# Decoder layer with self-attention, cross-attention and a top-two mixture of experts

A Trainium2 kernel in Tile, and a series of changes to it. Each change is traced through the code, then its result is given.

For each of four batches the kernel runs the attention sublayers out of SBUF pools, with TensorE writing PSUM tiles of tags such as `big` and `one`, ScalarE and VectorE draining them, and GpSimd working on SBUF tiles. The routing part then picks two experts per token, ranks the tokens by expert, and gives each choice a slot in the DRAM tensor `scratch`, which `send` fills by indirect scatters. A loop over 72 tiles of 128 slots runs `fetch`, `hidden` and `down` as a software pipeline, and `down` scatters each weighted expert output into the DRAM tensor `result`, adding to the rows stored there, which for three of the batches hold the shared-expert output. The rows are loaded back, normalised and written to the output. Tile derives the semaphores and slot waits from the tiles that each instruction reads and writes, except between members of a declared no-dependency group.

## The inputs

The reference program's inputs, by name, type and shape:

~~~text
x: float32 [4, 1024, 256]
ctx_1024: float32 [4, 154, 256]
fside_BxSxS2_0: float32 [4, 1024, 154]
L0_attn_cons_vec: float32 [16]
L0_attn_Wq: float32 [256, 256]
L0_attn_bq: float32 [256]
L0_attn_Wk: float32 [256, 256]
L0_attn_bk: float32 [256]
L0_attn_Wv: float32 [256, 256]
L0_attn_bv: float32 [256]
L0_attn_cg_W: float32 [256, 16]
L0_attn_cg_b: float32 [16]
L0_attn_am_W: float32 [16, 16]
L0_attn_am_b: float32 [16]
L0_attn_ca_Win: float32 [256, 768]
L0_attn_ca_bin: float32 [768]
L0_attn_ca_Wout: float32 [256, 256]
L0_attn_ca_bout: float32 [256]
L0_attn_mc_Win: float32 [256, 768]
L0_attn_mc_bin: float32 [768]
L0_attn_mc_Wout: float32 [256, 256]
L0_attn_mc_bout: float32 [256]
L0_attn_Wo: float32 [256, 256]
L0_attn_bo: float32 [256]
L0_xattn_Wq: float32 [256, 256]
L0_xattn_bq: float32 [256]
L0_xattn_Wk: float32 [256, 256]
L0_xattn_bk: float32 [256]
L0_xattn_Wv: float32 [256, 256]
L0_xattn_bv: float32 [256]
L0_xattn_Wo: float32 [256, 256]
L0_xattn_bo: float32 [256]
L0_xattn_distance_scaling: float32 []
L0_ffn_gate_w: float32 [256, 8]
L0_ffn_w_gate: float32 [8, 256, 512]
L0_ffn_w_up: float32 [8, 256, 512]
L0_ffn_w_down: float32 [8, 512, 256]
L0_ffn_ws_gate: float32 [256, 512]
L0_ffn_ws_up: float32 [256, 512]
L0_ffn_ws_down: float32 [512, 256]
~~~

## The kernel

This version passes the check below. Parts that the changes do not touch are left out, as marked.

~~~python
from contextlib import ExitStack
import concourse.bass as bass
import concourse.tile as tile
from concourse import mybir
from concourse.masks import make_identity, make_upper_triangular
from concourse._compat import with_exitstack
F32 = mybir.dt.float32
I32 = mybir.dt.int32
U32 = mybir.dt.uint32
AF = mybir.ActivationFunctionType
ALU = mybir.AluOpType
AX = mybir.AxisListType
PSUM = bass.MemoryType.PSUM
P = 128
B, S, H = 4, 1024, 256
S2 = 154
HK = S2 // 2
NT = S // P
NC2 = H // P
NH, HD = 16, 16
EXB = 10
QW = 256
NG = NH // 4
MH, MD = 4, 64
MR = 31
VW = HD + 1
VP = NH * VW + 16
NE, D = 8, 512
NF = D // P
WE = 3 * NC2 * D
RW = H + 2
TILES = 72
CAUSAL_W = 0.7
META_W = (0.9 - 0.8) / 0.2 * 0.3
LN_EPS = 1e-5
def run(gen):
    for _ in gen:
        pass
@with_exitstack
def decoder_layer(ctx: ExitStack, tc: tile.TileContext, a, out):
    nc = tc.nc
    ctx.enter_context(nc.allow_non_contiguous_dma(reason="bias columns"))
    const = ctx.enter_context(tc.tile_pool(name="const", bufs=1))
    ypool = ctx.enter_context(tc.tile_pool(name="y", bufs=1))
    pbig = ctx.enter_context(tc.tile_pool(name="pbig", bufs=2, space=PSUM))
    pone = ctx.enter_context(tc.tile_pool(name="pone", bufs=3, space=PSUM))
    pacc = ctx.enter_context(tc.tile_pool(name="pacc", bufs=1, space=PSUM))
    def big():
        return pbig.tile([P, 2, 512], F32, tag="big", name="big")
    def small():
        return pone.tile([P, 512], F32, tag="one", name="one")
    def acc():
        return pacc.tile([P, 512], F32, tag="acc", name="acc")
    def flat(t):
        return t.rearrange("p a b -> p (a b)")
    xd = a["x"].rearrange("b (t p) d -> b p t d", p=P)
    od = out.rearrange("b (t p) d -> b p t d", p=P)
    ys = []
    def load_y(b):
        ys.append(ypool.tile([P, NT, H], F32, tag="y", name=f"y{b}", bufs=2))
        nc.sync.dma_start(ys[b], xd[b])
    load_y(0)
    ident = const.tile([P, P], F32, name="ident")
    make_identity(nc, ident)
    eps_t = const.tile([P, 1], F32, name="eps_t")
    nc.vector.memset(eps_t, LN_EPS)
    tiny_t = const.tile([P, 1], F32, name="tiny_t")
    nc.vector.memset(tiny_t, 1e-9)
    zero_t = const.tile([P, 1], F32, name="zero_t")
    nc.gpsimd.memset(zero_t, 0.0)
    prob = const.tile([P, B * NT, NE], F32, name="prob")
    gw = const.tile([P, NC2, NE], F32, name="gw")
    dram = ctx.enter_context(tc.tile_pool(name="dram", bufs=1, space=bass.MemoryType.DRAM))
    scratch = dram.tile([TILES * P, RW], F32, name="scratch")
    kept = [dram.tile([S, H], F32, name=f"kept{b}") for b in range(B - 2)]
    result = dram.tile([B * S + TILES * P, H], F32, name="result")
    def rows(b):
        return result[b * S : (b + 1) * S, :].rearrange("(t p) d -> p t d", p=P)
    def iota(dst, pattern, base, per_partition):
        nc.gpsimd.iota(
            dst,
            pattern=pattern,
            base=base,
            channel_multiplier=per_partition,
            allow_small_or_imprecise_dtypes=True,
        )
    def ln_stats(y, t, mv, work):
        st = work.tile([P, nc.vector.BN_STATS_DIM], F32, tag="bnst", name="bnst", bufs=3)
        nc.vector.bn_stats(st, y[:, t, :])
        nc.vector.bn_aggr(mv[:, t, :], st)
    def ln_rstd(mv, work, lo, hi):
        n = hi - lo
        rstd = work.tile([P, NT], F32, tag="rstd", name="rstd", bufs=2)
        nc.scalar.activation(rstd[:, :n], mv[:, lo:hi, 1], AF.Sqrt, bias=eps_t)
        nc.vector.reciprocal(rstd[:, :n], rstd[:, :n])
        return rstd
    def ln_apply(y, t, mv, rstd, i):
        nc.vector.tensor_scalar(
            y[:, t, :], y[:, t, :], mv[:, t, 0:1], rstd[:, i : i + 1], ALU.subtract, ALU.mult
        )
    def transpose_tokens(dst, y, only=None):
        for c in range(NC2) if only is None else (only,):
            ps = big()
            for t in range(NT):
                nc.tensor.transpose(
                    ps[:, t // 4, (t % 4) * P : (t % 4 + 1) * P], y[:, t, c * P : (c + 1) * P], ident
                )
            nc.scalar.copy(dst[:, c, :], flat(ps))
    with tc.tile_pool(name="wA", bufs=1) as wA, tc.tile_pool(name="work", bufs=2) as work:
        def load_plain(name, src, n):
            t = wA.tile([P, src.shape[0] // P, n], F32, tag=name, name=name)
            nc.sync.dma_start(t, src.rearrange("(c p) n -> p c n", p=P))
            return t
        def load_head_cols(name, src):
            st = work.tile([P, NC2, H], F32, tag="ex", name="stage", bufs=EXB)
            nc.sync.dma_start(st, src.rearrange("(c p) n -> p c n", p=P))
            t = wA.tile([P, NC2, NH, 32], F32, tag=name, name=name)
            nc.gpsimd.memset(t, 0.0)
            for c in range(NC2):
                nc.gpsimd.tensor_copy(
                    t[:, c, :, 0:HD], st[:, c, :].rearrange("p (h d) -> p h d", d=HD)
                )
            return t.rearrange("p c h w -> p c (h w)")
        def load_head_bias(name, src):
            t = wA.tile([P, NG], F32, tag=name, name=name)
            nc.vector.memset(t, 0.0)
            v = src.rearrange("(g j d) -> j d g", j=4, d=HD)
            for j in range(4):
                nc.sync.dma_start(t[32 * j : 32 * j + HD, :], v[j])
            return t
        def load_cols(name, src):
            t = wA.tile([P, src.shape[0] // P], F32, tag=name, name=name)
            nc.sync.dma_start(t, src.rearrange("(c p) -> p c", p=P))
            return t
        def load_bcast(name, src):
            t = wA.tile([P, H], F32, tag=name, name=name)
            nc.sync.dma_start(t, src.unsqueeze(0).to_broadcast([P, H]))
            return t
        pads = work.tile([P, 2, S], F32, tag="ctok", name="pads", bufs=1)
        nc.vector.memset(pads[:, 0, :], 0.0)
        idv = ident.rearrange("p (j w) -> p j w", w=HD)
        last_of = const.tile([P, 1], F32, name="last_of")
        nc.vector.reduce_sum(last_of, idv[:, :, HD - 1], axis=AX.X)
        nc.vector.tensor_scalar(pads[:, 1, :], pads[:, 0, :], last_of, None, ALU.subtract)
        qkd = [dram.tile([NG * P, S], F32, name=n) for n in ("q_rows", "k_rows")]
        def rows_of(i, half, lo):
            return qkd[i].rearrange("(t h w) s -> t h w s", t=NC2, w=32)[half, :, lo : lo + HD, :]
        mxcol = []
        for i in range(2):
            m = wA.tile([P, 2, 4, 32], F32, name=f"mxcol_{i}")
            nc.gpsimd.memset(m, 0.0)
            mxcol.append(m)
        wq = load_plain("wq", a["L0_attn_Wq"], H)
        bq = load_cols("bq", a["L0_attn_bq"])
        cgs = work.tile([P, NC2, NH], F32, tag="cgs", name="cgs", bufs=1)
        nc.sync.dma_start(cgs, a["L0_attn_cg_W"].rearrange("(c p) h -> p c h", p=P))
        cgw = wA.tile([P, NC2, NH, HD], F32, tag="cgw", name="cgw")
        for c in range(NC2):
            nc.gpsimd.tensor_copy(cgw[:, c], cgs[:, c, :].unsqueeze(2).to_broadcast([P, NH, HD]))
        cgw = cgw.rearrange("p c h w -> p c (h w)")
        am = work.tile([18, NH], F32, tag="am", name="am", bufs=1)
        nc.sync.dma_start(am[0:16, :], a["L0_attn_am_W"])
        nc.sync.dma_start(am[16:17, :], a["L0_attn_am_b"].unsqueeze(0))
        nc.sync.dma_start(am[17:18, :], a["L0_attn_cg_b"].unsqueeze(0))
        amr = work.tile([18, NH, HD], F32, tag="ex", name="amr", bufs=EXB)
        nc.vector.tensor_copy(amr, am.unsqueeze(2).to_broadcast([18, NH, HD]))
        amr = amr.rearrange("p h w -> p (h w)")
        cons = work.tile([18, 1], F32, tag="cons", name="cons", bufs=1)
        nc.vector.memset(cons, 1.0)
        nc.sync.dma_start(cons[0:16, :], a["L0_attn_cons_vec"].unsqueeze(1))
        cgb = wA.tile([P, NC2], F32, tag="cgb", name="cgb")
        ps = small()
        for g in range(NC2):
            nc.tensor.matmul(
                ps[:, g : g + 1], amr[:, g * P : (g + 1) * P], cons, start=True, stop=True
            )
        nc.vector.tensor_scalar(cgb, ps[:, 0:NC2], 0.5, None, ALU.mult)
        wk = load_plain("wk", a["L0_attn_Wk"], H)
        bk = load_cols("bk", a["L0_attn_bk"])
        wv = load_plain("wv", a["L0_attn_Wv"], H)
        bv = load_bcast("bv", a["L0_attn_bv"])
        for i in range(2):
            for half in range(NC2):
                nc.sync.dma_start(rows_of(i, half, HD), pads[:, i, :])
        def load_mha(k, w_out):
            win = load_plain(k + "win", a[f"L0_attn_{k}_Win"], 3 * H)
            bin_ = a[f"L0_attn_{k}_bin"]
            mbq = load_cols(k + "bq", bin_[0:H])
            mbk = load_cols(k + "bk", bin_[H : 2 * H])
            mbv = load_bcast(k + "bv", bin_[2 * H : 3 * H])
            wout = load_plain(k + "wout", a[f"L0_attn_{k}_Wout"], H)
            bout = load_cols(k + "bout", a[f"L0_attn_{k}_bout"])
            nc.vector.tensor_scalar(bout, bout, w_out, None, ALU.mult)
            return win, mbq, mbk, mbv, wout, bout
        ca = load_mha("ca", CAUSAL_W)
        bo = load_bcast("bo", a["L0_attn_bo"])
        def ex_tile(shape, name):
            return work.tile(shape, F32, tag="ex", name=name, bufs=EXB)
        def biased(out, ps, bias, low):
            nc.vector.tensor_tensor_reduce(
                out=out,
                in0=ps,
                in1=bias,
                scale=-1.0,
                scalar=3.0e38,
                op0=ALU.add,
                op1=ALU.min,
                accum_out=low,
            )
        def qk_tile(name):
            return work.tile([P, S], F32, tag="qk", name=name, bufs=6)
        def project(w, lo, xT):
            ps = big()
            for tb in range(2):
                for c in range(NC2):
                    nc.tensor.matmul(
                        ps[:, tb, :],
                        w[:, c, lo : lo + P],
                        xT[:, c, tb * 512 : (tb + 1) * 512],
                        start=(c == 0),
                        stop=(c == NC2 - 1),
                    )
            return ps
        def values(xT, w, lo, bias, v, heads, d, pad):
            for t in range(NT):
                ps = small()
# ... lines 227 to 242 left out
        class Clock:
            def __init__(self):
                self.now, self.due = 0, []
            def later(self, n, fn):
                self.due.append((self.now + n, fn))
            def step(self):
                self.now += 1
                ready = [f for at, f in self.due if at <= self.now]
                self.due = [(at, f) for at, f in self.due if at > self.now]
                for f in ready:
                    f()
            def finish(self):
                while self.due:
                    self.step()
        def maxima_rows(mx, q):
            n = mx.shape[1]
            ps = small()
            for t in range(n):
                nc.tensor.transpose(
                    ps[:, t * P : (t + 1) * P], mx[:, t].rearrange("p j w -> p (j w)"), ident
                )
            nc.vector.tensor_tensor(q, ps[:, 0 : n * P], q, ALU.add)
        def divide(avs, g, t0, n, ctok):
# ... lines 266 to 269 left out
            rs = work.tile([P, 4, 4], F32, tag="rs", name="rs")
# ... lines 271 to 278 left out
            )
        def to_features(ctok, dst, scale):
            for c in range(NC2):
                for half in range(2):
# ... lines 283 to 293 left out
        class Self:
            def __init__(self, xT, v, ctok):
                self.xT, self.v, self.ctok = xT, v, ctok
                self.clock = Clock()
                self.st = [{} for _ in range(NG)]
# ... lines 299 to 318 left out
            def load(self, g):
                for i, n in enumerate("qk"):
                    t = self.st[g][n] = qk_tile(n)
                    nc.sync.dma_start(t, qkd[i][g * P : (g + 1) * P, :])
            def maxima(self, n):
# ... lines 324 to 327 left out
                if s == 0:
                    st["mxp", part] = work.tile([P, 2, 2, 4], F32, tag="mxp", name="mxp")
# ... lines 330 to 342 left out
                if s == 7:
                    mx = mxcol[u % 2]
                    def rows():
                        nc.vector.tensor_tensor(
                            mx[:, :, :, MR], mxp[:, :, 0, :], mxp[:, :, 1, :], ALU.max
                        )
                        maxima_rows(mx, st["q"][:, part * QW : (part + 1) * QW])
                    self.clock.later(2, rows)
            def exponentials(self, n, alone):
# ... lines 352 to 380 left out
                if s in (3, 7):
                    def product():
# ... lines 383 to 394 left out
                        avs = work.tile([P, QW], F32, tag="avq", name="avq", bufs=3)
# ... lines 396 to 419 left out
        def mha_units(qk, v, weight, cx):
# ... lines 421 to 437 left out
            def exponentials(u, pss):
                t = u % NT
                if t % 4 == 0:
                    sums[u // 4] = work.tile([P, 4, 2], F32, tag="sums", name="sums", bufs=3)
                sm = sums[u // 4]
                nmx = work.tile([P, 2], F32, tag="nmx", name="nmx", bufs=3)
# ... lines 444 to 471 left out
            def product(u):
# ... lines 473 to 487 left out
                if t % 4 == 3:
                    avs = work.tile([P, 512], F32, tag="avs", name="avs")
                    nc.scalar.copy(avs, av)
                    sm = sums[u // 4]
                    rs = work.tile([P, 4, 2], F32, tag="rs2", name="rs2")
                    nc.vector.reciprocal(rs, sm)
                    rb = work.tile([P, 4, 2, MD], F32, tag="rb", name="rb", bufs=1)
# ... lines 495 to 518 left out
        def out_features(w, cx, c):
            ps = big()
            for tb in range(2):
                for pair in range(2):
                    nc.tensor.matmul(
                        ps[:, tb, :],
                        w[4][:, pair, c * P : (c + 1) * P],
                        cx[:, pair, tb * 512 : (tb + 1) * 512],
                        start=(pair == 0),
                        stop=(pair == 1),
                    )
            return ps
        class Cross:
            def __init__(self, xT, kx, vx, bias, ctok):
                self.xT, self.kx, self.vx, self.ctok = xT, kx, vx, ctok
                self.bias = bias
                self.clock = Clock()
                self.q, self.ex, self.pt = {}, {}, {}
            def project_q(self, g):
                q = self.q[g] = qk_tile("xq")
                qs = project(xwq, g * P, self.xT)
                nc.vector.tensor_scalar(
                    q, flat(qs), xbq[:, g : g + 1], HD**-0.5, ALU.add, ALU.mult
                )
            def scores(self, n):
# ... lines 544 to 558 left out
                mx = work.tile([P, 4], F32, tag="xmx", name="xmx", bufs=3)
# ... lines 560 to 594 left out
            def product(self, n):
# ... lines 596 to 608 left out
                avs = work.tile([P, QW], F32, tag="avq", name="avx", bufs=3)
                nc.scalar.copy(avs, av[:, 0:QW])
                self.clock.later(2, lambda: divide(avs, g, 2 * tp, 2, self.ctok))
        def close_sublayer(y, product):
            mv = work.tile([P, NT, nc.vector.BN_AGGR_DIM], F32, tag="mv", name="mv")
# ... lines 614 to 623 left out
            for t in range(NT):
                ln_apply(y, t, mv, rstd, t)
                if t % 2 == 1:
                    yield
        def add_bias(y, bias):
            for t in range(NT):
                nc.gpsimd.tensor_tensor(y[:, t, :], y[:, t, :], bias, ALU.add)
        lead = 12
        begun = {}
        def begin(b):
            y = ys[b]
            xT = work.tile([P, NC2, S], F32, tag="xT", name="xT", bufs=1)
# ... lines 636 to 638 left out
            v16 = work.tile([P, NT, VP], F32, tag="v16", name="v16", bufs=1)
# ... lines 640 to 645 left out
            v64 = work.tile([P, NT, H], F32, tag="v64", name="v64", bufs=1)
# ... lines 647 to 654 left out
        def end(b, cx4):
            y = ys[b]
            def cross_out(ps, tok):
                for c in range(NC2):
                    nc.tensor.matmul(
                        ps, cx4[:, c, tok], xwo[:, c, :], start=(c == 0), stop=(c == NC2 - 1)
                    )
            yield from close_sublayer(y, cross_out)
            x2T = work.tile([P, NC2, S], F32, tag="cm", name="x2T", bufs=1)
# ... lines 664 to 696 left out
        nds = wA.tile([P, 1], F32, tag="nds", name="nds")
        nc.sync.dma_start(nds, a["ds"].to_broadcast([P, 1]))
        nds2 = work.tile([P, 1], F32, tag="nds2", name="nds2", bufs=1)
# ... lines 700 to 702 left out
        for b in range(B):
            y = ys[b]
            bias = work.tile([P, NT, S2], F32, tag="bias", name="bias", bufs=1)
            nc.sync.dma_start(bias, a["fside_BxSxS2_0"][b].rearrange("(t p) k -> p t k", p=P))
            cn = work.tile([HK, 2, H], F32, tag="cn", name="cn", bufs=1)
            nc.sync.dma_start(cn, a["ctx_1024"][b].rearrange("(c p) d -> p c d", p=HK))
            sa, xT, v64 = begun[b]
            sa.ctok = ctok = work.tile([P, NT, H], F32, tag="ctok", name="ctok", bufs=1)
# ... lines 711 to 714 left out
            for n in range(total):
# ... lines 716 to 723 left out
                if g == 3 and s == 20:
# ... lines 725 to 729 left out
                    cx2 = work.tile([P, NC2, S], F32, tag="cx", name="cx2", bufs=1)
# ... lines 731 to 733 left out
                if b == 0 and n == 40:
                    empty = work.tile([P, RW], F32, tag="rb", name="empty", bufs=1)
# ... lines 736 to 743 left out
            cm = work.tile([P, NC2, S], F32, tag="cm", name="cm", bufs=1)
# ... lines 745 to 752 left out
            v64m = work.tile([P, NT, H], F32, tag="v64", name="v64m", bufs=1)
            cx3 = work.tile([P, NC2, S], F32, tag="cx", name="cx3", bufs=1)
# ... lines 755 to 765 left out
            for c in range(NC2):
                nc.gpsimd.tensor_scalar(
                    cm[:, c, :], cm[:, c, :], 1.0 - META_W, mc[5][:, c : c + 1], ALU.mult, ALU.add
                )
            ahead = begin(b + 1) if b + 1 < B else iter(())
            for c in range(NC2):
                ps = out_features(mc, cx3, c)
                nc.vector.tensor_tensor(cm[:, c, :], flat(ps), cm[:, c, :], ALU.add)
                next(ahead, None)
            def self_out(ps, tok):
                for c in range(NC2):
                    nc.tensor.matmul(
                        ps, cm[:, c, tok], wo[:, c, :], start=(c == 0), stop=(c == NC2 - 1)
                    )
            for _ in close_sublayer(y, self_out):
                next(ahead, None)
            cT = work.tile([P, NC2, S2], F32, tag="cT", name="cT", bufs=1)
            ps = big()
            for c in range(NC2):
                for k in range(2):
# ... lines 786 to 789 left out
                    )
            nc.scalar.copy(cT, ps[:, :, 0:S2])
            kx = work.tile([P, NG, S2], F32, tag="kx", name="kx", bufs=1)
            ps = big()
# ... lines 794 to 802 left out
            for g in range(NG):
                nc.scalar.activation(
                    kx[:, g, :],
                    ps[:, g // 2, (g % 2) * S2 : (g % 2 + 1) * S2],
                    AF.Identity,
                    bias=xbk[:, g : g + 1],
                )
            vx = work.tile([HK, 2, VP], F32, tag="vx", name="vx", bufs=1)
            nc.gpsimd.memset(vx, 1.0)
            for k in range(2):
                ps = small()
# ... lines 814 to 826 left out
                )
            bf = bias.rearrange("p t k -> p (t k)")
            nc.scalar.activation(bf, bf, AF.Ln, bias=tiny_t)
            nc.vector.tensor_scalar(bf, bf, nds, None, ALU.mult)
            x1T = work.tile([P, NC2, S], F32, tag="cm", name="x1T", bufs=1)
            transpose_tokens(x1T, y)
            add_bias(y, xbo)
            xtok = work.tile([P, NT, H], F32, tag="ctok", name="xtok", bufs=1)
            xa = Cross(x1T, kx, vx, bias, xtok)
            xa.project_q(0)
            total = 4 * 8
            for n in range(total + 4):
                if n < total:
                    xa.scores(n)
                    if n % 8 == 3 and n // 8 < NG - 1:
                        xa.project_q(n // 8 + 1)
                if 2 <= n < total + 2:
                    xa.flip(n - 2)
                if n >= 4 and n % 2 == 1:
                    xa.product(n - 4)
                next(ahead, None)
                xa.clock.step()
            xa.clock.finish()
            cx4 = work.tile([P, NC2, S], F32, tag="cx", name="cx4", bufs=1)
            run(to_features(xtok, cx4, 1.0))
# ... lines 852 to 855 left out
    NTT = B * NT
    xp = ctx.enter_context(tc.tile_pool(name="route", bufs=1))
    fw = ctx.enter_context(tc.tile_pool(name="ffn", bufs=2))
    wctx = ctx.enter_context(ExitStack())
    wpool = wctx.enter_context(tc.tile_pool(name="wexp", bufs=1))
    for b in range(B - 2):
        ys[b] = xp.tile([P, NT, H], F32, name=f"y{b}again")
        nc.sync.dma_start(ys[b], kept[b].rearrange("(t p) d -> p t d", p=P))
    shw = fw.tile([P, WE], F32, tag="shw", name="shw", bufs=1)
    wall = wpool.tile([P, NE * WE], F32, name="wall")
    def load_weights(dst, sg, su, sd):
        for src, lo, n in ((sg, 0, NC2), (su, NC2 * D, NC2), (sd, 2 * NC2 * D, NF)):
            w = src.shape[-1]
            nc.sync.dma_start(
                dst[:, lo : lo + n * w].rearrange("p (c f) -> p c f", c=n),
                src.rearrange("(c p) f -> p c f", p=P),
            )
# ... lines 873 to 880 left out
    def rt(name, shape, dt=F32):
        return xp.tile(shape, dt, tag=name, name=name)
    def last(t):
        return t.unsqueeze(2).to_broadcast([P, NTT, NE])
    def k1(name, shape=(P, NTT, NE)):
        return fw.tile(list(shape), F32, tag="k1", name=name, bufs=8)
    steps = rt("steps", [P, NTT])
    tileno = fw.tile([1, TILES], F32, tag="hT", name="tileno")
    tail = rt("tail", [P, 2, NTT, 2])
    ob = k1("ob", (P, 2, P))
    ones, before = ob[:, 0, :], ob[:, 1, :]
    iota(steps, [[P, NTT]], 0, 0)
    iota(tileno, [[1, TILES]], 0, 0)
    own = rt("own", [P, TILES])
    iota(own, [[P, TILES]], B * S, 1)
    iota(tail[:, :, :, 0], [[0, 2], [P, NTT]], 0, 1)
    nc.gpsimd.memset(ones, 1.0)
    make_upper_triangular(nc, before, 1.0, diag=False)
    red = rt("red", [P, NTT])
    nc.vector.reduce_max(red, prob, axis=AX.X)
    nc.vector.tensor_tensor(prob, prob, last(red), ALU.subtract)
    nc.scalar.activation(prob, prob, AF.Exp)
    nc.vector.reduce_sum(red, prob, axis=AX.X)
    nc.vector.reciprocal(red, red)
    nc.vector.tensor_tensor(prob, prob, last(red), ALU.mult)
    rev = rt("rev", [P, NE])
    for e in range(NE):
        nc.vector.memset(rev[:, e : e + 1], float(NE - e))
    hot, tops = [], []
    for k in range(2):
        m = rt(f"m{k}", [P, NTT])
        oh = rt(f"oh{k}", [P, NTT, NE])
        nc.vector.reduce_max(m, prob, axis=AX.X)
        nc.vector.tensor_tensor(oh, prob, last(m), ALU.is_equal)
        nc.vector.tensor_tensor(oh, oh, rev.unsqueeze(1).to_broadcast([P, NTT, NE]), ALU.mult)
        nc.vector.reduce_max(red, oh, axis=AX.X)
        nc.vector.tensor_tensor(oh, oh, last(red), ALU.is_equal)
        if k == 0:
            nc.vector.scalar_tensor_tensor(prob, oh, -2.0, prob, ALU.mult, ALU.add)
        hot.append(oh)
        tops.append(m)
    both = k1("both")
    nc.vector.tensor_tensor(both, hot[0], hot[1], ALU.add)
    bf = both.rearrange("p t e -> p (t e)")
    ps = small()
    nc.tensor.matmul(ps[:, 0 : NTT * NE], ones, bf, start=True, stop=True)
    nc.tensor.matmul(ps[:, NTT * NE :], before, bf, start=True, stop=True)
    run0 = k1("run0")
    rank = k1("rank")
    nc.vector.tensor_copy(run0.rearrange("p t e -> p (t e)"), ps[:, 0 : NTT * NE])
    nc.vector.tensor_tensor(
        rank.rearrange("p t e -> p (t e)"),
        ps[:, NTT * NE :],
        run0.rearrange("p t e -> p (t e)"),
        ALU.subtract,
    )
    step, cur = 1, run0
    while step < NTT:
        nxt = k1(f"run{step}")
        nc.vector.tensor_copy(nxt[:, 0:step, :], cur[:, 0:step, :])
        nc.vector.tensor_tensor(nxt[:, step:, :], cur[:, step:, :], cur[:, : NTT - step, :], ALU.add)
        step, cur = 2 * step, nxt
    nc.vector.tensor_tensor(rank, rank, cur, ALU.add)
    cmp = k1("cmp", (P, NE, NTT))
    nc.vector.tensor_tensor(
        cmp,
        cur[:, NTT - 1, :].unsqueeze(2).to_broadcast([P, NE, NTT]),
        steps.unsqueeze(1).to_broadcast([P, NE, NTT]),
        ALU.is_gt,
    )
# ... lines 951 to 958 left out
    first = rt("first", [P, NE])
    nc.vector.tensor_tensor(first, upto, nt0, ALU.subtract)
    nc.vector.tensor_scalar(first, first, float(P), None, ALU.mult)
    nc.vector.tensor_tensor(rank, rank, first.unsqueeze(1).to_broadcast([P, NTT, NE]), ALU.add)
    place = rt("place", [P, 2, NTT], U32)
    for k in range(2):
        mine = k1("mine")
        nc.vector.tensor_tensor(mine, hot[k], rank, ALU.mult)
        nc.vector.reduce_sum(red, mine, axis=AX.X)
        nc.vector.tensor_copy(place[:, k, :], red)
        nc.vector.scalar_tensor_tensor(
            tail[:, k, :, 0], tail[:, k, :, 0], -1.0 * B * S, red, ALU.add, ALU.subtract
        )
    owner = fw.tile([1, TILES, NE], F32, tag="hT", name="owner")
    nc.vector.tensor_tensor(
        owner,
        upto[0:1].unsqueeze(1).to_broadcast([1, TILES, NE]),
        tileno.unsqueeze(2).to_broadcast([1, TILES, NE]),
        ALU.is_le,
    )
    eoff = rt("eoff", [1, TILES])
    nc.vector.reduce_sum(eoff, owner, axis=AX.X)
    nc.vector.tensor_scalar(eoff, eoff, float(NE - 1), float(WE), ALU.min, ALU.mult)
    eint = rt("eint", [1, TILES], I32)
    nc.vector.tensor_copy(eint, eoff)
    nc.vector.tensor_tensor(red, tops[0], tops[1], ALU.add)
    nc.vector.tensor_scalar(red, red, 1e-20, None, ALU.add)
    nc.vector.reciprocal(red, red)
    for k in range(2):
        nc.vector.tensor_tensor(tail[:, k, :, 1], tops[k], red, ALU.mult)
    def send(b):
        for t in range(0, NT, 2):
            for k in range(2):
                st = fw.tile([P, 2, RW], F32, tag="st", name="st", bufs=4)
                g0 = b * NT + t
                nc.scalar.copy(st[:, :, 0:H], ys[b][:, t : t + 2, :])
                nc.vector.tensor_copy(st[:, :, H:RW], tail[:, k, g0 : g0 + 2, :])
                for i in range(2):
                    ins = nc.gpsimd.indirect_dma_start(
                        out=scratch[:, :],
                        out_offset=bass.IndirectOffsetOnAxis(
                            ap=place[:, k, g0 + i : g0 + i + 1], axis=0
                        ),
                        in_=st[:, i, :],
                        in_offset=None,
                    )
                    tc.declare_no_dep(ins.ins, group="send", reason="places are unique")
                    tc.add_to_no_dep_group("send", ins.ins)
    def shared(b, add):
        x2T = fw.tile([P, NC2, S], F32, tag="x2T", name="x2T", bufs=1)
        transpose_tokens(x2T, ys[b])
        def down(tb, hid):
            for tp in range(2):
                ps = small()
                for i in range(2):
                    tok = 2 * tp + i
                    for f in range(NF):
                        nc.tensor.matmul(
                            ps[:, i * H : (i + 1) * H],
                            hid[:, f, tok * P : (tok + 1) * P],
                            shw[:, 2 * NC2 * D + f * H : 2 * NC2 * D + (f + 1) * H],
                            start=(f == 0),
                            stop=(f == NF - 1),
                        )
                add(ps, tb * 4 + 2 * tp)
        pend = None
        for tb in range(2):
            hid = fw.tile([P, NF, 512], F32, tag="hid", name="hid")
            for f in range(NF):
                ps = big()
                for i in range(2):
                    for c in range(NC2):
                        lo = (i * NC2 + c) * D + f * P
                        nc.tensor.matmul(
                            ps[:, i, :],
                            shw[:, lo : lo + P],
                            x2T[:, c, tb * 512 : (tb + 1) * 512],
                            start=(c == 0),
                            stop=(c == NC2 - 1),
                        )
                sl = fw.tile([P, 512], F32, tag="sl", name="sl", bufs=2)
                nc.scalar.activation(sl, ps[:, 0, :], AF.Silu)
                nc.vector.tensor_tensor(hid[:, f, :], ps[:, 1, :], sl, ALU.mult)
            if pend:
                down(*pend)
            pend = (tb, hid)
        down(*pend)
    xts, hids, offs = {}, {}, {}
    def fetch(i):
        xg = k1("xg", (P, RW))
        nc.sync.dma_start(xg, scratch[i * P : (i + 1) * P, :])
        to = fw.tile([P, 1], U32, tag="to", name="to", bufs=5)
        by = fw.tile([P, 1], F32, tag="by", name="by", bufs=5)
        at = fw.tile([P, 1], F32, tag="at", name="at", bufs=5)
        nc.gpsimd.tensor_tensor(at, xg[:, H : H + 1], own[:, i : i + 1], ALU.add)
        nc.gpsimd.tensor_copy(to, at)
        nc.gpsimd.tensor_copy(by, xg[:, H + 1 : H + 2])
        ps = small()
        for c in range(NC2):
            nc.tensor.transpose(ps[:, c * P : (c + 1) * P], xg[:, c * P : (c + 1) * P], ident)
        xt = k1("xt", (P, NC2 * P))
        nc.scalar.copy(xt, ps[:, 0 : NC2 * P])
        xts[i] = xt, to, by
    def hidden(i):
        if i % 4 == 0:
# ... lines 1064 to 1070 left out
            for j in range(4):
                offs[i + j] = vals[j]
        off = offs.pop(i)
        xt = xts[i][0]
        ps = big()
        for g in range(2):
            for c in range(NC2):
                nc.tensor.matmul(
                    ps[:, g, :],
                    xt[:, c * P : (c + 1) * P],
                    wall[:, bass.ds(off + (g * NC2 + c) * D, D)],
                    start=(c == 0),
                    stop=(c == NC2 - 1),
                )
        sl = fw.tile([P, D], F32, tag="sl", name="slr", bufs=2)
        nc.scalar.activation(sl, ps[:, 0, :], AF.Silu)
        hid = fw.tile([P, D], F32, tag="hid", name="hidr")
        nc.vector.tensor_tensor(hid, ps[:, 1, :], sl, ALU.mult)
        hids[i] = hid, off
    def down(i):
        hid, off = hids.pop(i)
        ps = small()
        for f in range(NF):
            nc.tensor.transpose(ps[:, f * P : (f + 1) * P], hid[:, f * P : (f + 1) * P], ident)
        hT = fw.tile([P, D], F32, tag="hT", name="hT")
        nc.scalar.copy(hT, ps)
        po = acc()
        for f in range(NF):
            nc.tensor.matmul(
                po[:, 0:H],
                hT[:, f * P : (f + 1) * P],
                wall[:, bass.ds(off + 2 * NC2 * D + f * H, H)],
                start=(f == 0),
                stop=(f == NF - 1),
            )
        yo = k1("yo", (P, H))
        _, to, by = xts.pop(i)
        nc.scalar.activation(yo, po[:, 0:H], AF.Copy, scale=by)
        nc.gpsimd.indirect_dma_start(
            out=result[:, :],
            out_offset=bass.IndirectOffsetOnAxis(ap=to, axis=0),
            in_=yo,
            in_offset=None,
            compute_op=ALU.add,
        )
    for b in (2, 0, 1, 3):
        send(b)
    nc.sync.dma_start(rows(B - 1), ys[B - 1])
    def begin_result(b):
        def add(ps, t0):
            so = fw.tile([P, 2, H], F32, tag="so", name="so", bufs=2)
            nc.vector.tensor_tensor(
                so.rearrange("p t d -> p (t d)"),
                ps,
                ys[b][:, t0 : t0 + 2, :].rearrange("p t d -> p (t d)"),
                ALU.add,
            )
            nc.sync.dma_start(rows(b)[:, t0 : t0 + 2, :], so)
        return add
    for b in (2, 0, 1):
        shared(b, begin_result(b))
    fetch(0)
    fetch(1)
    for i in range(TILES + 1):
        if i + 2 < TILES:
            fetch(i + 2)
        if i < TILES:
            hidden(i)
        if i > 0:
            down(i - 1)
    wctx.close()
    back = ctx.enter_context(tc.tile_pool(name="back", bufs=1))
    res = {}
    for b in (B - 1, 0, 1, 2):
        res[b] = back.tile([P, NT, H], F32, name=f"res{b}")
        nc.sync.dma_start(res[b], rows(b))
    def norm(b, t0, n):
        y = res[b]
        mv = fw.tile([P, NT, nc.vector.BN_AGGR_DIM], F32, tag="mv", name="mv")
        for t in range(t0, t0 + n):
            ln_stats(y, t, mv, fw)
        rstd = ln_rstd(mv, fw, t0, t0 + n)
        off = fw.tile([P, NT], F32, tag="off", name="off")
        nc.vector.scalar_tensor_tensor(
            off[:, 0:n], mv[:, t0 : t0 + n, 0], -1.0, rstd[:, 0:n], ALU.mult, ALU.mult
        )
        for i in range(n):
            t = t0 + i
            nc.scalar.activation(
                y[:, t, :], y[:, t, :], AF.Identity, bias=off[:, i : i + 1], scale=rstd[:, i : i + 1]
            )
            if i % 4 == 3 or i == n - 1:
                lo = t0 + i // 4 * 4
                nc.sync.dma_start(od[b][:, lo : t + 1, :], y[:, lo : t + 1, :])
    def end_result(ps, t0):
        y = res[B - 1][:, t0 : t0 + 2, :].rearrange("p t d -> p (t d)")
        nc.vector.tensor_tensor(y, ps, y, ALU.add)
        norm(B - 1, t0, 2)
    shared(B - 1, end_result)
    for b in range(B - 1):
        norm(b, 0, NT)
_TRANSPOSED = {"xWqT": "L0_xattn_Wq", "xWkT": "L0_xattn_Wk", "xWvT": "L0_xattn_Wv", "xWoT": "L0_xattn_Wo"}
def kernel(**inputs):
    import numpy as np
    import concourse.bacc as bacc
    from concourse.bass_utils import run_bass_kernel_spmd
    host = {k: np.asarray(v) for k, v in inputs.items()}
    for new, old in _TRANSPOSED.items():
        host[new] = host.pop(old).T
    host["ds"] = host.pop("L0_xattn_distance_scaling").reshape(1, 1)
    nc = bacc.Bacc("TRN2", target_bir_lowering=False, num_devices=1)
    arrays, aps = {}, {}
    for name, v in host.items():
        v = np.ascontiguousarray(v)
        arrays[f"in_{name}_dram"] = v
        aps[name] = nc.dram_tensor(
            f"in_{name}_dram", v.shape, mybir.dt.from_np(v.dtype), kind="ExternalInput"
        ).ap()
    out = nc.dram_tensor("out_dram", (B, S, H), F32, kind="ExternalOutput").ap()
    with tile.TileContext(nc) as tc:
        decoder_layer(tc, aps, out)
    r = run_bass_kernel_spmd(nc, [arrays], core_ids=[0])
    return r.results[0]["out_dram"]
~~~

## The check

Each version is built for the chip and then run in the instruction-level simulator with its race detector on. The run must end, and the outputs must be finite and agree with the reference within bounds. A version can fail by a data race (a PSUM bank conflict among them), a semaphore race, a deadlock, NaN or inf, wrong values, a read of memory that it has not written, or a refusal by the build. The simulator fills memory that was never written with NaN and refuses most reads of bytes that still belong to an earlier tile. Tile gives a tile its slot at its first write; tiles of one tag take their slots in the order in which the code first writes them, while other ready work may be reordered; a deadlock over slots is found when the kernel is built.

## Change 1, to the kernel above

~~~diff
--- before.py
+++ after.py
@@ -989,10 +989,10 @@
     def send(b):
         for t in range(0, NT, 2):
             for k in range(2):
-                st = fw.tile([P, 2, RW], F32, tag="st", name="st", bufs=4)
+                st = fw.tile([P, 2, RW], F32, tag="st", name="st", bufs=2)
                 g0 = b * NT + t
-                nc.scalar.copy(st[:, :, 0:H], ys[b][:, t : t + 2, :])
-                nc.vector.tensor_copy(st[:, :, H:RW], tail[:, k, g0 : g0 + 2, :])
+                nc.gpsimd.tensor_copy(st[:, :, 0:H], ys[b][:, t : t + 2, :])
+                nc.gpsimd.tensor_copy(st[:, :, H:RW], tail[:, k, g0 : g0 + 2, :])
                 for i in range(2):
                     ins = nc.gpsimd.indirect_dma_start(
                         out=scratch[:, :],
~~~

The change cuts the buffers of tag `st` in `send` from four to two and moves both copies into `st` to GpSimd. Two things are to be checked: whether each `st` slot is rewritten only after both scatters from its former tile have read it, despite the `send` no-dependency group, and whether both GpSimd copies have landed in `st` before the scatters read it.

Each `st` tile is written by two copies and read by two scatters, `in_=st[:, i, :]`. `declare_no_dep` and `add_to_no_dep_group` both receive `ins.ins`, a scatter, so group `send` holds 64 scatters (4 batches, 4 token pairs, 2 choices, 2 rows) and no copy. It lifts the order among their writes to `scratch[:, :]`. The release of a tile depends on all its accessors, so the third tile's first copy waits for both scatters of the first tile. Those scatters wait on the copies of their own tile and on other work that comes before them in the code, such as `place`, so the wait closes no circle with two slots.

The copies cover columns 0:256 and 256:258, the whole of RW = 258, and read `ys[b]` and `tail`, both in SBUF. The Trainium skill's GPSIMD page says that consecutive Pool instructions do not order the eight cores, while a wait on the producer's completion semaphore does. Each scatter reads bytes of both copies, neither copy is in the group, and so Tile makes it wait for their completion.

Verdict: it passes the check.

Result: the version passed the check.

## Change 2, on top of change 1

~~~diff
--- before.py
+++ after.py
@@ -73,9 +73,7 @@
     dram = ctx.enter_context(tc.tile_pool(name="dram", bufs=1, space=bass.MemoryType.DRAM))
     scratch = dram.tile([TILES * P, RW], F32, name="scratch")
     kept = [dram.tile([S, H], F32, name=f"kept{b}") for b in range(B - 2)]
-    result = dram.tile([B * S + TILES * P, H], F32, name="result")
-    def rows(b):
-        return result[b * S : (b + 1) * S, :].rearrange("(t p) d -> p t d", p=P)
+    result = dram.tile([2 * B * S + TILES * P, H], F32, name="result")
     def iota(dst, pattern, base, per_partition):
         nc.gpsimd.iota(
             dst,
@@ -892,8 +890,8 @@
     iota(steps, [[P, NTT]], 0, 0)
     iota(tileno, [[1, TILES]], 0, 0)
     own = rt("own", [P, TILES])
-    iota(own, [[P, TILES]], B * S, 1)
-    iota(tail[:, :, :, 0], [[0, 2], [P, NTT]], 0, 1)
+    iota(own, [[P, TILES]], 2 * B * S, 1)
+    iota(tail[:, :, :, 0], [[B * S, 2], [P, NTT]], 0, 1)
     nc.gpsimd.memset(ones, 1.0)
     make_upper_triangular(nc, before, 1.0, diag=False)
     red = rt("red", [P, NTT])
@@ -967,7 +965,7 @@
         nc.vector.reduce_sum(red, mine, axis=AX.X)
         nc.vector.tensor_copy(place[:, k, :], red)
         nc.vector.scalar_tensor_tensor(
-            tail[:, k, :, 0], tail[:, k, :, 0], -1.0 * B * S, red, ALU.add, ALU.subtract
+            tail[:, k, :, 0], tail[:, k, :, 0], -2.0 * B * S, red, ALU.add, ALU.subtract
         )
     owner = fw.tile([1, TILES, NE], F32, tag="hT", name="owner")
     nc.vector.tensor_tensor(
@@ -1004,9 +1002,14 @@
                     )
                     tc.declare_no_dep(ins.ins, group="send", reason="places are unique")
                     tc.add_to_no_dep_group("send", ins.ins)
-    def shared(b, add):
+    res = [None] * B
+    def shared(b):
         x2T = fw.tile([P, NC2, S], F32, tag="x2T", name="x2T", bufs=1)
         transpose_tokens(x2T, ys[b])
+        if b != 1 and b != B - 1:
+            res[b] = fw.tile([P, NT, H], F32, tag="res", name="res")
+        else:
+            res[b] = ys[b]
         def down(tb, hid):
             for tp in range(2):
                 ps = small()
@@ -1020,7 +1023,13 @@
                             start=(f == 0),
                             stop=(f == NF - 1),
                         )
-                add(ps, tb * 4 + 2 * tp)
+                t0 = tb * 4 + 2 * tp
+                nc.vector.tensor_tensor(
+                    res[b][:, t0 : t0 + 2, :].rearrange("p t d -> p (t d)"),
+                    ps,
+                    ys[b][:, t0 : t0 + 2, :].rearrange("p t d -> p (t d)"),
+                    ALU.add,
+                )
         pend = None
         for tb in range(2):
             hid = fw.tile([P, NF, 512], F32, tag="hid", name="hid")
@@ -1093,7 +1102,7 @@
         for f in range(NF):
             nc.tensor.transpose(ps[:, f * P : (f + 1) * P], hid[:, f * P : (f + 1) * P], ident)
         hT = fw.tile([P, D], F32, tag="hT", name="hT")
-        nc.scalar.copy(hT, ps)
+        nc.vector.tensor_copy(hT, ps)
         po = acc()
         for f in range(NF):
             nc.tensor.matmul(
@@ -1106,29 +1115,18 @@
         yo = k1("yo", (P, H))
         _, to, by = xts.pop(i)
         nc.scalar.activation(yo, po[:, 0:H], AF.Copy, scale=by)
-        nc.gpsimd.indirect_dma_start(
+        ins = nc.gpsimd.indirect_dma_start(
             out=result[:, :],
             out_offset=bass.IndirectOffsetOnAxis(ap=to, axis=0),
             in_=yo,
             in_offset=None,
-            compute_op=ALU.add,
         )
+        tc.declare_no_dep(ins.ins, group="back", reason="rows are unique")
+        tc.add_to_no_dep_group("back", ins.ins)
     for b in (2, 0, 1, 3):
         send(b)
-    nc.sync.dma_start(rows(B - 1), ys[B - 1])
-    def begin_result(b):
-        def add(ps, t0):
-            so = fw.tile([P, 2, H], F32, tag="so", name="so", bufs=2)
-            nc.vector.tensor_tensor(
-                so.rearrange("p t d -> p (t d)"),
-                ps,
-                ys[b][:, t0 : t0 + 2, :].rearrange("p t d -> p (t d)"),
-                ALU.add,
-            )
-            nc.sync.dma_start(rows(b)[:, t0 : t0 + 2, :], so)
-        return add
     for b in (2, 0, 1):
-        shared(b, begin_result(b))
+        shared(b)
     fetch(0)
     fetch(1)
     for i in range(TILES + 1):
@@ -1140,35 +1138,32 @@
             down(i - 1)
     wctx.close()
     back = ctx.enter_context(tc.tile_pool(name="back", bufs=1))
-    res = {}
-    for b in (B - 1, 0, 1, 2):
-        res[b] = back.tile([P, NT, H], F32, name=f"res{b}")
-        nc.sync.dma_start(res[b], rows(b))
-    def norm(b, t0, n):
+    routed = []
+    for b in range(B):
+        for k in range(2):
+            r = back.tile([P, NT, H], F32, name=f"r{b}{k}")
+            lo = k * B * S + b * S
+            nc.sync.dma_start(r, result[lo : lo + S, :].rearrange("(t p) d -> p t d", p=P))
+            routed.append(r)
+    shared(B - 1)
+    def finish(b):
         y = res[b]
+        nc.gpsimd.tensor_tensor(routed[2 * b], routed[2 * b], routed[2 * b + 1], ALU.add)
+        nc.vector.tensor_tensor(y, y, routed[2 * b], ALU.add)
         mv = fw.tile([P, NT, nc.vector.BN_AGGR_DIM], F32, tag="mv", name="mv")
-        for t in range(t0, t0 + n):
+        for t in range(NT):
             ln_stats(y, t, mv, fw)
-        rstd = ln_rstd(mv, fw, t0, t0 + n)
+        rstd = ln_rstd(mv, fw, 0, NT)
         off = fw.tile([P, NT], F32, tag="off", name="off")
-        nc.vector.scalar_tensor_tensor(
-            off[:, 0:n], mv[:, t0 : t0 + n, 0], -1.0, rstd[:, 0:n], ALU.mult, ALU.mult
-        )
-        for i in range(n):
-            t = t0 + i
+        nc.vector.scalar_tensor_tensor(off, mv[:, :, 0], -1.0, rstd, ALU.mult, ALU.mult)
+        for t in range(NT):
             nc.scalar.activation(
-                y[:, t, :], y[:, t, :], AF.Identity, bias=off[:, i : i + 1], scale=rstd[:, i : i + 1]
+                y[:, t, :], y[:, t, :], AF.Identity, bias=off[:, t : t + 1], scale=rstd[:, t : t + 1]
             )
-            if i % 4 == 3 or i == n - 1:
-                lo = t0 + i // 4 * 4
-                nc.sync.dma_start(od[b][:, lo : t + 1, :], y[:, lo : t + 1, :])
-    def end_result(ps, t0):
-        y = res[B - 1][:, t0 : t0 + 2, :].rearrange("p t d -> p (t d)")
-        nc.vector.tensor_tensor(y, ps, y, ALU.add)
-        norm(B - 1, t0, 2)
-    shared(B - 1, end_result)
-    for b in range(B - 1):
-        norm(b, 0, NT)
+            if t % 4 == 3:
+                nc.sync.dma_start(od[b][:, t - 3 : t + 1, :], y[:, t - 3 : t + 1, :])
+    for b in range(B):
+        finish(b)
 _TRANSPOSED = {"xWqT": "L0_xattn_Wq", "xWkT": "L0_xattn_Wk", "xWvT": "L0_xattn_Wv", "xWoT": "L0_xattn_Wo"}
 def kernel(**inputs):
     import numpy as np
~~~

The change gives each token's two expert outputs separate rows of `result`, writes them plainly without mutual ordering, and adds them to the shared output in SBUF. Two things are to be checked: whether `at` gives each slot a distinct row, covering every row that `routed` loads, and whether those loads wait for every write in group `back`.

The iota sets `tail[:, k, :, 0]` to k * 4096 + token, and 8192 (the added `-2.0 * B * S`) and the slot number `red` are then taken off. `own` holds 8192 + slot, so `at` is k * 4096 + token, exact in fp32. Every token is sent for both k, so the 8192 filled slots name rows 0 to 8191 once each. The eight loads start at `k * B * S + b * S` and take 1024 rows, the same 8192 rows. A slot with a stored tail of zero goes to `own` itself, a row from 8192 to 17407, the last of `result`.

Group `back` holds only the 72 scatters, which no longer accumulate, so their writes to distinct rows need no mutual order. The `routed` loads are not members, and their source overlaps `out=result[:, :]` of every scatter, so each load waits for all of them.

`res[2]` and `res[0]` fill the two slots of tag `res`. `res[1]` and `res[3]` are `ys[b]`, updated element by element after the transposes read it.

Verdict: it passes the check.

Result: the version passed the check.

## Change 3, on top of change 2

~~~diff
--- before.py
+++ after.py
@@ -965,7 +965,7 @@
         nc.vector.reduce_sum(red, mine, axis=AX.X)
         nc.vector.tensor_copy(place[:, k, :], red)
         nc.vector.scalar_tensor_tensor(
-            tail[:, k, :, 0], tail[:, k, :, 0], -2.0 * B * S, red, ALU.add, ALU.subtract
+            tail[:, k, :, 0], tail[:, k, :, 0], -1.0 * B * S, red, ALU.add, ALU.subtract
         )
     owner = fw.tile([1, TILES, NE], F32, tag="hT", name="owner")
     nc.vector.tensor_tensor(
~~~

The change replaces the constant `-2.0 * B * S` by `-1.0 * B * S` in the first column of `tail`, while `own` keeps its base of `2 * B * S`. Two things are to be checked: whether `tail` plus `own` gives `at` the rows of `result` that `routed` loads, and whether rows of real tokens and of unused slots stay distinct, as group `back` declares.

`tail[:, k, :, 0]` starts as k * 4096 + token and now loses 4096 and the slot number `red`. `own` holds 8192 + slot. `nc.gpsimd.tensor_tensor(at, xg[:, H : H + 1], own[:, i : i + 1], ALU.add)` therefore gives k * 4096 + token + 4096. First choices go to rows 4096 to 8191 and second choices to rows 8192 to 12287. No filled slot names a row below 4096, and `own` alone starts at 8192. The first load, into `r` for b = 0 and k = 0, reads rows 0 to 1023 of `result`. In the printed code the plain scatters are the only writers of `result`, so all 1024 rows by 256 columns were never written and hold NaN.

Distinctness is no longer assured either: a slot with a stored tail of zero goes to row 8192 + slot, which for a slot below 4096 lies inside the second choices' range, while group `back` declares no dependency between the two writes. Such collisions touch only rows from 8192 on, which no load reads, so they put nothing into the loaded rows; the NaN comes from the unwritten rows, at that first load.

Verdict: it produces NaN or inf.

Result: the version produced NaN or inf.

~~~text
NonfiniteError: result_90 has 262144 nan elements, 100%
~~~

## Change 4, on top of change 2

~~~diff
--- before.py
+++ after.py
@@ -967,7 +967,7 @@
         nc.vector.scalar_tensor_tensor(
             tail[:, k, :, 0], tail[:, k, :, 0], -2.0 * B * S, red, ALU.add, ALU.subtract
         )
-    owner = fw.tile([1, TILES, NE], F32, tag="hT", name="owner")
+    owner = fw.tile([1, TILES, NE], F32, tag="sl", name="owner")
     nc.vector.tensor_tensor(
         owner,
         upto[0:1].unsqueeze(1).to_broadcast([1, TILES, NE]),
~~~

The change moves the tile `owner` from tag `hT` to tag `sl` in the pool `fw`. Two things are to be checked: whether the slots of tag `sl`, sized to their largest tile, hold `owner` within the SBUF space available, and whether `owner` is written and read by the `eoff` reduction without blocking, or being overwritten by, the later `sl` tiles.

`owner` is [1, 72, 8] F32, 576 elements or 2304 bytes per partition. The other tiles of tag `sl`, [P, 512] and [P, D], take 2048 bytes, so the two `sl` slots grow by 256 bytes each. In tag `hT`, `tileno` takes 288 bytes and the tiles of `down` 2048, so without `owner` its two slots shrink from 2304 to 2048 bytes. Both sizes are multiples of 32, and the pool `fw` needs exactly as much space as the version it starts from.

`owner` is the first `sl` tile in the code. The comparison that writes it reads `upto` and `tileno`, neither of them in `sl`, so it takes a free slot. Its only reader is `nc.vector.reduce_sum(eoff, owner, axis=AX.X)`, which writes an `xp` tile and waits on no other `sl` tile. The first `sl` tile of `shared(2)` takes the second slot. The next one takes the slot of `owner` after that reduction has ended, so nothing overwrites `owner` and no wait returns to it.

Verdict: it passes the check.

Result: the version passed the check.

## Change 5, on top of change 2

~~~diff
--- before.py
+++ after.py
@@ -883,7 +883,7 @@
     def k1(name, shape=(P, NTT, NE)):
         return fw.tile(list(shape), F32, tag="k1", name=name, bufs=8)
     steps = rt("steps", [P, NTT])
-    tileno = fw.tile([1, TILES], F32, tag="hT", name="tileno")
+    tileno = fw.tile([1, TILES], F32, tag="sl", name="tileno")
     tail = rt("tail", [P, 2, NTT, 2])
     ob = k1("ob", (P, 2, P))
     ones, before = ob[:, 0, :], ob[:, 1, :]
~~~

The change moves the tile `tileno` from tag `hT` to tag `sl` in the pool `fw`, while `owner` stays in tag `hT`. Two things are to be checked: whether `tileno` keeps its `sl` slot until the comparison that writes `owner` has read it, and whether the later tiles of tags `sl` and `hT` can all get slots in first-write order without a circular wait.

`tileno` is [1, 72] F32, 288 bytes, inside the 2048-byte slots of tag `sl`. The GpSimd call `iota(tileno, [[1, TILES]], 0, 0)` writes it, the first `sl` tile in the code. Its reader is the Vector comparison with `ALU.is_le` that writes `owner`. The release of the slot depends on that comparison. With `bufs=2` the first `sl` tile of `shared(2)` takes the other slot, and the second waits until the comparison has ended, so `tileno` is intact when read.

`owner` is now the first tile of tag `hT`, so it finds both slots free and needs no release. The comparison waits only for `upto`, which the line for `first` already used, and for `tileno`, already in its slot. In `hT`, `down(0)` takes the second slot and `down(1)` that of `owner`, after `nc.vector.reduce_sum(eoff, owner, axis=AX.X)`. That reduction reads `owner` alone. The waits for the slots of `tileno` and `owner` thus point back to the comparison and the reduction, and neither of these waits on a later `sl` or `hT` tile.

Verdict: it passes the check.

Result: the version passed the check.
